# A change to a kernel

A Trainium2 kernel in raw Bass. Each change is traced through the code before it is run; then its result is given, and at the end why.

## The inputs

The reference program's inputs, by name, type and shape:

~~~text
x: float32 [16, 56, 128]
ctx_1024: float32 [16, 1500, 128]
mask_BxSxS2_ik1: int32 [16, 56, 1500]
g_xattn: float32 [2]
g_ffn: float32 [2]
L0_xattn_Wq: float32 [128, 128]
L0_xattn_bq: float32 [128]
L0_xattn_Wk: float32 [128, 128]
L0_xattn_bk: float32 [128]
L0_xattn_Wv: float32 [128, 128]
L0_xattn_bv: float32 [128]
L0_xattn_Wo: float32 [128, 128]
L0_xattn_bo: float32 [128]
L0_ffn_gate_w: float32 [128, 8]
L0_ffn_w1: float32 [8, 128, 512]
L0_ffn_b1: float32 [8, 512]
L0_ffn_w2: float32 [8, 512, 128]
L0_ffn_b2: float32 [8, 128]
L1_xattn_wq_kernel: float32 [128, 128]
L1_xattn_wq_bias: float32 [128]
L1_xattn_wk_kernel: float32 [128, 128]
L1_xattn_wk_bias: float32 [128]
L1_xattn_wv_kernel: float32 [128, 128]
L1_xattn_wv_bias: float32 [128]
L1_xattn_wo_kernel: float32 [128, 128]
L1_xattn_wo_bias: float32 [128]
L1_ffn_gate_W: float32 [128, 8]
L1_ffn_W1: float32 [8, 128, 64]
L1_ffn_b1: float32 [8, 64]
L1_ffn_W2: float32 [8, 64, 128]
L1_ffn_b2: float32 [8, 128]
L1_ffn_Ws1: float32 [128, 64]
L1_ffn_bs1: float32 [64]
L1_ffn_Ws2: float32 [64, 128]
L1_ffn_bs2: float32 [128]
L1_ffn_route_scale: float32 []
~~~

## The kernel

This version passes the check below. Parts that the changes do not touch are left out, as marked.

~~~python
from contextlib import ExitStack
import concourse.bass as bass
from concourse import mybir
ALU = mybir.AluOpType
ACT = mybir.ActivationFunctionType
AX = mybir.AxisListType
F32 = mybir.dt.float32
F16 = mybir.dt.float16
I32 = mybir.dt.int32
LAYERS = 2
B, S, D, S2 = 16, 56, 128, 1500
H = 16
HD = D // H
PAIRS = H // 2
PR = 2 * HD
G = B // 2
T = 2 * S
NB = LAYERS * B
KT, KP = 12, 125
CH, CW = 3, 500
KPC = CW // KP
KW = 128
VW = PR + 1
MASK0 = 3 * PR
SHIFT0 = MASK0 + S
ROWS = SHIFT0 + 2
SHIFT0_L0 = 3 * PR
ROWS_L0 = SHIFT0_L0 + 2
HALF = 64
HP = PAIRS // 2
SHW = CW // 2
RING = 4
NMAX = CH * PAIRS
MAXES_PER_KT = NMAX // KT
E_LAG = 3
AV_LAG = E_LAG + 2
QK_SCALE = 4.0
EXP_SCALE = 1.0 / (QK_SCALE * QK_SCALE * float(HD) ** 0.5)
BIG = 32768.0
EPS = 1e-5
E0, F0C = 8, 4
E1, F1 = 8, 64
NE = 8
COLS = {}
# ... lines 45 to 50 left out
NCOLS = _at
BO, GX, GF, RS, NBC = 0, 2 * D, 2 * D + 2, 2 * D + 4, 2 * D + 5
def has_k(s):
    return -1 <= s <= NB - 2
def has_v(s):
    return 0 <= s <= NB - 1
def has_m(s):
    return 0 <= s <= NB - 1
def has_q(s):
    return s % 2 == 1 and -1 <= s <= NB - 3
def has_a(s):
    return s % 2 == 1 and 3 <= s <= NB + 1
def has_f(s):
    return s % 2 == 0 and 4 <= s <= NB + 2
def has_end(s):
    return s % 2 == 1 and 5 <= s <= NB + 3
def has_mask(s):
    return s == 4 or s % 2 == 0 and B <= s <= NB - 4
def is_batch(n):
    return 0 <= n < NB
def layer_of(n):
    return n // B
def tile_at(kt, lag):
    return (1, kt - lag) if kt >= lag else (2, kt - lag + KT)
def kv_uses(s):
    uses = []
    if has_k(s):
        uses += [(2, "k0", 1), (4, "k1", 1), (6, "k2", 1)]
    if has_v(s):
        uses += [(8, "v0", 1), (9, "v1", 1), (10, "v2", 1)]
    return uses
def fh_uses(s):
    uses = []
    if has_q(s):
        uses += [(4, "qT", 2), (5 if s < 0 else 6, "q", 1)]
    if has_a(s):
        uses += [(10, "h0", 1), (11, "h1", 1)]
    if has_f(s) and layer_of(s - 3) == 0:
        uses += [(e - 2, f"h{e}", 1) for e in range(2, 8)]
    return uses
def fy_uses(s):
    uses = []
    if has_m(s - 1):
        uses.append((0, "ct", 1))
    if has_end(s):
        uses += [(1, "y2", 0), (2, "y3", 1), (4, "yb", 1)]
    if is_batch(s - 2):
        uses.append((5, "sum", 1))
    if has_a(s):
        uses += [(7, "y", 1), (9, "xT", 1), (10, "lg", 1)]
    if has_f(s):
        uses += [(7, "gT", 1)] + [(10, "y0", 0), (10, "y1", 1)]
    return sorted(uses, key=lambda u: u[0])
def issued_before(uses, s, kt):
    if kt > 0:
        return [(0, u[1]) for u in uses(s) if u[0] == kt - 1]
    return [(1, u[1]) for u in uses(s - 1) if u[0] == KT - 1]
def experts_of(i):
    e = 4 * (i // 2) + i % 2
    return e, e + 2
def columns_of(e):
    return slice(D * (e % 4), D * (e % 4 + 1))
def before(uses, s, freed=False):
    return sum(u[2] if freed else 1 for t in range(-1, s) for u in uses(t))
def upto(uses, s, name, freed=False):
    n = before(uses, s, freed)
    for u in uses(s):
        n += u[2] if freed else 1
        if u[1] == name:
            return n
    raise KeyError((s, name))
def links(s):
    n = 0
    if has_m(s - 1):
        n += 2
    if has_q(s):
        n += 2
    if has_a(s):
        n += 2 + (layer_of(s - 2) == 0)
    if has_f(s):
        n += 6 + 3 * (layer_of(s - 3) == 1)
    return n
def pool_links(s):
    n = 0
    if has_q(s):
        n += 3
    if is_batch(s - 2):
        n += 1
    if has_a(s):
        n += 2
    if has_end(s):
        n += 3
    return n
def opens_layer(n):
    return n in (B, B + 1)
def b_total(n, c):
    return sum(96 if layer_of(t) == 0 else 80 if opens_layer(t) and c == CH - 1 else 64 for t in range(n + 1))
def q_total(n):
    return sum(192 if layer_of(t) == 0 else 112 if opens_layer(t) else 96 for t in range(n + 1))
def qexp_total(n):
    return sum(32 if layer_of(t) == 0 else 16 for t in range(n % 2, n + 1, 2))
def pair_at(n, m):
    c, i = divmod(m, PAIRS)
    return (c, HP * (i % 2) + i // 2) if layer_of(n) == 0 else (c, i)
class Step:
    def __init__(self, s):
        self.s = s
    def at(self, f):
        return f(self.s)
STEPS = range(-1, NB + 4)
def run_steps(step):
    for s in STEPS:
        step(Step(s))
def build(nc, x, ctxT, mask, wpack, bqrow, bcast, wo, bvc, w1_0, w2_0, b2_0, w1_1, w2_1, b2_1, ws2, bs1, out):
    with ExitStack() as ctx:
        def sb(name, shape, dt=F32):
            return ctx.enter_context(nc.sbuf_tensor(name, shape, dt))
        def ps(name, shape):
            return ctx.enter_context(nc.psum_tensor(name, shape, F32))
        def sem(name):
            return ctx.enter_context(nc.semaphore(name))
        W = sb("W", [128, NCOLS])
        def w(name):
            a, b = COLS[name]
            return W[:, a:b]
# ... lines 176 to 195 left out
        X = sb("X", [T, G * D])
        C = sb("C", [128, S2])
        Chi = sb("Chi", [128, 2, S2], F16)
        Clo = sb("Clo", [128, 2, S2], F16)
        Whi = sb("Whi", [128, LAYERS, 2, D], F16)
        Wlo = sb("Wlo", [128, LAYERS, 2, D], F16)
# ... lines 202 to 204 left out
        kop = sb("kop", [128, 2, PAIRS, S2], F16)
        qmax = sb("qmax", [128, 2, PAIRS, 2, S], F16)
        qexp = sb("qexp", [128, 2, PAIRS, 2, S], F16)
        V = sb("V", [128, 2, KT, PAIRS, VW])
        P = sb("P", [128, RING, PAIRS * T])
# ... lines 210 to 224 left out
        keepT = sb("keepT", [1, T])
        qhi = sb("qhi", [128, T], F16)
        qlo = sb("qlo", [128, T], F16)
        mx = sb("mx", [T, 2, CH, PAIRS])
        m8 = sb("m8", [T, PAIRS])
        cc = sb("cc", [T, 2, 2, HP], F16)
        ct = sb("ct", [2 * PAIRS, T], F16)
        OM = sb("OM", [128, 2, 2 * T])
        rden = sb("rden", [128, 2 * T])
        ON = sb("ON", [128, 2, 2, 2, S])
        XF = sb("XF", [T, D])
# ... lines 236 to 248 left out
        HR = sb("HR", [128, E0 * F0C, T])
        ysc = sb("ysc", [T, 2, 4, D])
        acc = sb("acc", [T, 2, D])
        pMX = ps("pMX", [128, 2, 512])
        pST = ps("pST", [128, 2, 512])
        pO = ps("pO", [128, 512])
        pKV = ps("pKV", [128, 512])
# ... lines 256 to 259 left out
        init_c = sem("init_c")
        init_chi = sem("init_chi")
        chi_done = sem("chi_done")
        ctx_split = sem("ctx_split")
# ... lines 264 to 272 left out
        qexp_in = [sem("qexp_in0"), sem("qexp_in1")]
# ... lines 274 to 277 left out
        kv_ready, kv_free = sem("kv_ready"), sem("kv_free")
        mx_ready, max_done = sem("mx_ready"), sem("max_done")
        cc_ready = sem("cc_ready")
        st_ready, exp_done = sem("st_ready"), sem("exp_done")
# ... lines 282 to 295 left out
        def apart(eng):
            eng.sem_inc(passed, 1)
        def groups(f):
            return lambda s: sum(f(t) for t in range(-1, s))
        q_count, a_count, f_count, end_count = groups(has_q), groups(has_a), groups(has_f), groups(has_end)
        mask_count = groups(lambda t: has_q(t) and t + 1 >= B)
        def xg(g):
            return X[:, D * (g % G):D * (g % G + 1)]
# ... lines 304 to 456 left out
        def _(pool):
# ... lines 458 to 477 left out
            def links_before(s):
                return sum(pool_links(t) for t in range(-1, s))
            def low_part(st, c):
                if not has_k(st.s):
                    return
                cols = slice(c * CW, (c + 1) * CW)
                pool.wait_ge(kv_free, st.at(lambda s: upto(kv_uses, s, f"k{c}", True)))
                apart(pool)
                if st.s >= 0:
                    pool.wait_ge(kop_in[c], b_total(st.s, c))
                    apart(pool)
                nc.gpsimd.tensor_copy(khi[:, cols], kfull[:, c, :]).then_inc(khi_done, 1)
                pool.wait_ge(khi_done, st.at(lambda s: CH * (s + 1) + c + 1))
                nc.gpsimd.tensor_tensor(klo[:, cols], kfull[:, c, :], khi[:, cols], ALU.subtract).then_inc(klo_done, 1)
            def mask_part(st, c):
                if has_q(st.s) and st.s + 1 >= B:
                    cols = slice(c * CW, (c + 1) * CW)
                    pool.wait_ge(kop_in[c], b_total(st.s, c))
                    apart(pool)
                    nc.gpsimd.tensor_copy(maskop[:, cols], maskraw[:, cols]).then_inc(maskop_done, 1)
            def step(st):
                s = st.s
                linked = [0]
                def link(ins):
                    linked[0] += 1
                    ins.then_inc(pool_link, 1)
                    pool.wait_ge(pool_link, links_before(s) + linked[0])
# ... lines 505 to 562 left out
                if s <= NB - 3:
                    for c in range(CH):
# ... lines 565 to 568 left out
                        if s >= 0:
                            pool.wait_ge(kv_ready, st.at(lambda s: upto(kv_uses, s, f"v{c}")))
                            apart(pool)
                        nc.gpsimd.tensor_copy(Chi[:, s % 2, cols], C[:, cols]).then_inc(chi_done, 1)
                        pool.wait_ge(chi_done, st.at(lambda s: CH * (s + 1) + c + 1))
                        nc.gpsimd.tensor_tensor(Clo[:, s % 2, cols], C[:, cols], Chi[:, s % 2, cols], ALU.subtract
                                                ).then_inc(ctx_split, 1)
            run_steps(step)
        @block.scalar
        def _(act):
            act.wait_ge(c_in, 16)
            for c in range(CH):
                cols = slice(c * CW, (c + 1) * CW)
                nc.scalar.activation(Chi[:, 0, cols], C[:, cols], ACT.Copy).then_inc(init_chi, 1)
            act.wait_ge(w_in, 112)
            nc.scalar.activation(gains[:, :], bc[:, GX:GX + 4], ACT.Tanh).then_inc(init_a, 1)
            act.wait_ge(init_v, 7)
            def exps(st, kt, h):
                back, tile = tile_at(kt, E_LAG)
                if not is_batch(st.s - back):
                    return
                slot = tile % RING
                act.wait_ge(st_ready, st.at(lambda s: 2 * (KT * (s - back) + tile) + h + 1))
                if h == 0 and (st.s > back or tile >= RING):
                    act.wait_ge(av_done, st.at(lambda s: KT * (s - back) + tile - RING + 1))
                nc.scalar.activation(P[0:KP, slot, h * 4 * T:(h + 1) * 4 * T], pST[0:KP, h, 0:4 * T], ACT.Exp,
                                     scale=EXP_SCALE).then_inc(exp_done, 1)
            def step(st):
                s = st.s
                for kt in range(KT):
                    exps(st, kt, 0)
                    for use in [u[1] for u in kv_uses(s) if u[0] == kt]:
                        c = int(use[1])
                        act.wait_ge(kv_ready, st.at(lambda s: upto(kv_uses, s, use)))
                        if use[0] == "k":
                            if s >= 0:
                                act.wait_ge(klo_done, st.at(lambda s: CH * s + c + 1))
                            nc.scalar.activation(kfull[:, c, :], pKV[:, 0:CW], ACT.Identity,
                                                 bias=bkp[:, 0:1] if s + 1 < B else w("bk1"), scale=1.0).then_inc(kv_free, 1)
                        else:
                            if s >= 2:
                                act.wait_ge(av_done, st.at(lambda s: KT * (s - 1)))
                            nc.scalar.activation(
                                V[0:KP, s % 2, 4 * c:4 * c + 4, :, 0:PR].rearrange("k t p i -> k (t p) i"),
                                pKV[0:KP, :].rearrange("k (m i) -> k m i", i=PR), ACT.Copy).then_inc(kv_free, 1)
                    exps(st, kt, 1)
                    if kt == 0 and has_q(s) and s + 1 >= B:
                        act.wait_ge(mask_done, st.at(lambda s: mask_count(s) + 1))
                        nc.scalar.activation(masksink, maskraw[:, :], ACT.Copy, accum_out=masksum[:, :]
                                             ).then_inc(masksum_done, 1)
                    if kt == 11 and has_a(s):
                        act.wait_ge(logit_done, st.at(lambda s: a_count(s) + 1))
                        if layer_of(s - 2) == 0:
                            nc.scalar.activation(ge[:, :], lg[:, :], ACT.Exp, bias=lneg[:, :], scale=1.0
                                                 ).then_inc(gexp_done, 1)
                        else:
                            nc.scalar.activation(ge[:, :], lg[:, :], ACT.Exp, scale=-1.0).then_inc(gexp_done, 1)
                    if kt == 8 and has_f(s):
                        act.wait_ge(fh_free, st.at(lambda s: before(fh_uses, s + 1, True)))
                        if layer_of(s - 3) == 0:
                            for half in (HR[:, 0:E0 * F0C // 2, :], HR[:, E0 * F0C // 2:, :]):
                                nc.scalar.activation(half, half, ACT.Gelu).then_inc(gelu_done, 1)
                        else:
                            nc.scalar.activation(HR[:, 0:4, :], HR[:, 0:4, :], ACT.Gelu).then_inc(gelu_done, 1)
                            nc.scalar.activation(HR[0:F1, 4, :], HR[0:F1, 4, :], ACT.Gelu).then_inc(gelu_done, 1)
            run_steps(step)
        @block.vector
        def _(dve):
            nc.vector.memset(qmax[:, :, :, :, :].rearrange("p b r j q -> p (b r j q)"), 0.0).then_inc(init_v, 1)
            Vf = V[:, :, :, :, :].rearrange("k b t p i -> k (b t p) i")
            nc.vector.memset(Vf[:, :, PR:PR + 1], 1.0).then_inc(init_v, 1)
# ... lines 640 to 650 left out
            for l in range(LAYERS):
                for m in range(2):
                    a = COLS[("wk", "wv")[m] + str(l)][0]
                    kv, hi, lo = W[:, a:a + D], Whi[:, l, m, :], Wlo[:, l, m, :]
                    if l == 0 and m == 0:
                        kv = kv.rearrange("d (r h p) -> d h r p", r=PR, h=2)
                        hi, lo = (x_.rearrange("d (h r p) -> d h r p", r=PR, h=2) for x_ in (hi, lo))
                    nc.vector.tensor_copy(hi, kv).then_inc(init_c, 1)
                    dve.wait_ge(init_c, 4 * l + 2 * m + 1)
                    nc.vector.tensor_tensor(lo, kv, hi, ALU.subtract).then_inc(init_c, 1)
# ... lines 661 to 669 left out
            def late_constants():
                nc.vector.memset(ones[:, :], 1.0).then_inc(init_l, 1)
                nc.vector.memset(gate[:, NE:NE + 1], 1.0).then_inc(init_l, 1)
                ig = ident[:, :].rearrange("p (g i) -> p g i", g=4)
                for k, (a, b) in enumerate(((0, HD), (HD, PR), (PR, PR + 1))):
                    nc.vector.tensor_reduce(rowmask[:, k:k + 1], ig[:, :, a:b], AX.XY, ALU.add).then_inc(init_l, 1)
                dve.wait_ge(init_l, 5)
                dve.wait_ge(wo_in, 16 * 8)
                dve.wait_ge(init_a, 1)
                for j in range(2):
                    for l in range(LAYERS):
                        for r in range(2):
                            nc.vector.tensor_scalar(bvm[:, l, r, j, :], ones[:, 0:S], rowmask[:, j:j + 1],
                                                    bvE[:, l, r:r + 1], ALU.mult, ALU.mult).then_inc(init_l, 1)
                    nc.vector.tensor_scalar(headmask[:, :, j, :], ones[:, :].rearrange("p (r q) -> p r q", r=2),
                                            rowmask[:, j:j + 1], rowmask[:, 2:3], ALU.mult, ALU.add).then_inc(init_l, 1)
                for l in range(LAYERS):
                    nc.vector.tensor_scalar(tbo[:, l, :], bc[0:T, BO + l * D:BO + (l + 1) * D], gains[0:T, l:l + 1], None,
                                            ALU.mult).then_inc(init_l, 1)
                dve.wait_ge(init_l, 17)
            def links_before(s):
                return sum(links(t) for t in range(-1, s))
            def step(st):
                s = st.s
                linked = [0]
                def link(ins, alone=False):
                    linked[0] += 1
                    k = linked[0]
                    ins.then_inc(dve_link, 1)
                    dve.wait_ge(dve_link, st.at(lambda s: links_before(s) + k))
                    if alone:
                        apart(dve)
                def ready(sem_, uses, back, name):
                    dve.wait_ge(sem_, st.at(lambda s: upto(uses, s - back, name)))
                def freed(sem_, uses, back, name):
                    dve.wait_ge(sem_, st.at(lambda s: upto(uses, s - back, name, True)))
# ... lines 706 to 775 left out
                def shares(kt):
                    p = ge if layer_of(s - 3) == 0 else gp
                    if kt == 1:
                        dve.wait_ge(gexp_done, a_count(s))
                        if layer_of(s - 3) == 1:
                            link(nc.vector.tensor_scalar(g1[:, :], ge[:, :], 1.0, None, ALU.add))
                            link(nc.vector.reciprocal(g2[:, :], g1[:, :]))
                            link(nc.vector.tensor_scalar(gp[:, :], g2[:, :], bc[0:T, RS:RS + 1], None, ALU.mult))
                    if kt == 2:
                        link(nc.vector.max(out=top[:, :], in_=p[:, :]))
                    if kt == 3:
                        link(nc.vector.memset(top[:, 2:8], -1.0e30))
                        link(nc.vector.match_replace(out=rest[:, :], in_to_replace=top[:, :], in_values=p[:, :], imm_value=0.0))
                    if kt == 4:
                        link(nc.vector.tensor_tensor(gden[:, :], top[:, 0:1], top[:, 1:2], ALU.add))
                        link(nc.vector.tensor_tensor(gsp[:, :], p[:, :], rest[:, :], ALU.subtract))
                    if kt == 5:
                        link(nc.vector.reciprocal(grd[:, :], gden[:, :]))
                        nc.vector.tensor_scalar(gate[:, 0:NE], gsp[:, :], grd[:, :], None, ALU.mult).then_inc(gate_done, 1)
                if s == 3:
                    dve.wait_ge(f_in, 16 * 5)
                for kt in range(KT):
                    if s == 2 and kt == 2:
                        late_constants()
                    if kt == 0 and has_m(s - 1):
                        dve.wait_ge(max_done, st.at(lambda s: NMAX * s))
                        link(nc.vector.tensor_reduce(m8[:, :], mx[:, (s - 1) % 2, :, :].rearrange("t c p -> t p c"), AX.X, ALU.max))
                        if s > 1:
                            dve.wait_ge(fy_ready, st.at(lambda s: upto(fy_uses, s - 1, "ct")))
                        mh = m8[:, :].rearrange("t (h p) -> t h p", h=2)
# ... lines 806 to 812 left out
                    if kt == AV_LAG and is_batch(s - 2):
                        dve.wait_ge(av_done, st.at(lambda s: KT * (s - 1)))
                        if s >= 4:
                            dve.wait_ge(on_done, st.at(lambda s: s - 3))
# ... lines 817 to 819 left out
                    if has_m(s):
                        m = MAXES_PER_KT * kt
                        dve.wait_ge(mx_ready, st.at(lambda s: NMAX * s + m + 1))
                        c, p = pair_at(s, m)
                        nc.vector.tensor_reduce(mx[:, s % 2, c, p:p + 1], pMX[0:T, 0, 0:CW], AX.X, ALU.max
                                                ).then_inc(max_done, 1)
                    if has_m(s):
                        m = MAXES_PER_KT * kt + 1
                        dve.wait_ge(mx_ready, st.at(lambda s: NMAX * s + m + 1))
                        c, p = pair_at(s, m)
                        nc.vector.tensor_reduce(mx[:, s % 2, c, p:p + 1], pMX[0:T, 1, 0:CW], AX.X, ALU.max
                                                ).then_inc(max_done, 1)
                    if has_f(s):
                        shares(kt)
                    if has_end(s) and kt == 11:
                        dve.wait_ge(ysum_done, end_count(s) + 1)
                        dve.wait_ge(fy_free, upto(fy_uses, s, "yb", True))
                        g = 2 + layer_of(s - 4)
                        nc.vector.scalar_tensor_tensor(out=xg((s - 5) // 2), in0=acc[:, 1, :],
# ... lines 839 to 854 left out
        def _(pe):
            pe.wait_ge(init_v, 9)
            pe.wait_ge(init_p, 12)
            def score_operands(n, tile):
                b = n % 2
                if tile == 0:
                    pe.wait_ge(qexp_in[b], qexp_total(n))
                    pe.wait_ge(shift_in, 32 * (n + 1))
                return b, slice(tile * KP, tile * KP + (KW if tile < KT - 1 else KP))
            def score_half(st, kt, h):
                back, tile = tile_at(kt, E_LAG)
                n = st.s - back
                if not is_batch(n) or layer_of(n) == 0:
                    return
                b, keys = score_operands(n, tile) if h == 0 else (n % 2, slice(tile * KP, tile * KP + (KW if tile < KT - 1 else KP)))
                pe.wait_ge(exp_done, 2 * (KT * n + tile) + h - 1)
                for i in range(4):
                    p = 4 * h + i
                    mm = nc.tensor.matmul(pST[0:keys.stop - keys.start, h, i * T:(i + 1) * T],
                                          kop[0:ROWS, b, p, keys],
                                          qexp[0:ROWS, b, p, :, :].rearrange("r j q -> r (j q)"),
                                          start=True, stop=True)
                mm.then_inc(st_ready, 1)
            def score_rows(st, kt):
                back, tile = tile_at(kt, E_LAG)
                n = st.s - back
                if not is_batch(n) or layer_of(n) == 1:
                    return
                b, keys = score_operands(n, tile)
                if n > 0 or tile > 0:
                    pe.wait_ge(exp_done, 2 * (KT * n + tile))
                for i in range(HP):
                    for h in range(2):
                        rows = slice(HALF * h, HALF * h + ROWS_L0)
                        mm = nc.tensor.matmul(pST[0:keys.stop - keys.start, h, i * T:(i + 1) * T],
                                              kop[rows, b, i, keys],
                                              qexp[rows, b, i, :, :].rearrange("r j q -> r (j q)"),
                                              start=True, stop=True)
                        if i == HP - 1:
                            mm.then_inc(st_ready, 1)
            def weigh(st, kt):
                back, last = tile_at(kt, AV_LAG)
                if not is_batch(st.s - back) or last % 2 == 0:
                    return
                b = (st.s - back) % 2
                if last == 1:
                    pe.wait_ge(kv_free, st.at(lambda s: upto(kv_uses, s - back, "v2", True)))
                    if st.s > back:
                        pe.wait_ge(o_free, st.at(lambda s: s - back))
                for tile in (last - 1, last):
                    for r in range(2):
                        pe.wait_ge(exp_done, st.at(lambda s: 2 * (KT * (s - back) + tile) + r + 1))
                        for g in range(4):
                            p = 4 * r + g
                            mm = nc.tensor.matmul(pO[32 * g:32 * g + VW, r * T:(r + 1) * T],
                                                  V[0:KP, b, tile, p, :], P[0:KP, tile % RING, p * T:(p + 1) * T],
                                                  start=(tile == 0 and r == 0), stop=(tile == KT - 1),
                                                  skip_group_check=True)
                    mm.then_inc(av_done, 1)
            def max_scores(st, m):
                n, b = st.s, st.s % 2
                c, p = pair_at(n, m)
                if m == 0:
                    pe.wait_ge(qmax_in, q_total(n))
                if m % PAIRS == 0:
                    pe.wait_ge(kop_in[c], b_total(n, c))
                if n > 0 or m > 1:
                    pe.wait_ge(max_done, NMAX * n + m - 1)
                if layer_of(n) == 0:
                    h, i = divmod(p, HP)
                    rows, slot = slice(HALF * h, HALF * h + SHIFT0_L0), i
                else:
                    rows, slot = slice(0, SHIFT0), p
                nc.tensor.matmul(pMX[0:T, m % 2, 0:CW], qmax[rows, b, slot, :, :].rearrange("r j q -> r (j q)"),
                                 kop[rows, b, slot, c * CW:(c + 1) * CW], start=True, stop=True).then_inc(mx_ready, 1)
            def step(st):
                s = st.s
                if s == 3:
                    pe.wait_ge(init_l, 17)
                    pe.wait_ge(f_in, 16 * 5)
                if s == 4:
                    pe.wait_ge(f2_in, 16 * 3)
                def free(sem_, uses, name):
                    first = before(uses, s) == 0 and uses(s)[0][1] == name
                    if not first:
                        def n(s):
                            u = [x for x in uses(s) if x[1] == name][0]
                            return upto(uses, s, name, True) - u[2]
                        pe.wait_ge(sem_, st.at(n))
                def early(use):
                    return use in ("y0", "y1")
                def small(use):
                    free(fy_free, fy_uses, use)
                    if use == "sum":
                        pe.wait_ge(o_free, st.at(lambda s: s - 1))
                        mm = nc.tensor.matmul(pFY[:, 0:2 * T], sel[:, :], OM[:, s % 2, :], start=True, stop=True)
                    elif use == "y":
                        pe.wait_ge(on_done, st.at(lambda s: s - 1))
                        l = layer_of(s - 2)
                        for r in range(2):
                            for j in range(2):
                                mm = nc.tensor.matmul(pFY[0:T, 0:D], ON[:, r, j, :, :].rearrange("p b q -> p (b q)"), woE[:, l, r, :],
                                                      start=(r == 0 and j == 0), stop=(r == 1 and j == 1))
                    elif use == "xT":
                        pe.wait_ge(xnf_done, st.at(lambda s: a_count(s) + 1))
                        mm = nc.tensor.transpose(pFY[:, 0:T], xnf[:, :], ident[0:T, 0:T])
                    elif use == "lg":
                        mm = nc.tensor.matmul(pFY[0:T, 0:NE], xnfT[:, :], w(f"gate{layer_of(s - 2)}"),
                                              start=True, stop=True)
                    elif use == "gT":
                        pe.wait_ge(gate_done, st.at(lambda s: f_count(s) + 1))
                        mm = nc.tensor.transpose(pFY[0:NE + 1, 0:T], gate[:, :], ident[0:T, 0:T])
                    elif use == "ct":
                        pe.wait_ge(cc_ready, st.at(lambda s: s))
                        mm = nc.tensor.transpose(pFY[0:2 * PAIRS, 0:T // 2].bitcast(F16),
                                                 cc[:, :, :, :].rearrange("t h i p -> t (h i p)"), ident16[0:T, 0:T])
                    elif use == "yb":
                        l = layer_of(s - 4)
                        if l == 1:
                            nc.tensor.matmul(pFY[0:T, 0:D], HR[0:F1, 4, :], ws2b[:, :], start=True, stop=False)
                        mm = nc.tensor.matmul(pFY[0:T, 0:D], gateT[:, :], b2x[:, l, :], start=(l == 0), stop=True)
                    else:
                        if use == "y0":
                            if s == 4:
                                pe.wait_ge(f3_in, 32)
                            pe.wait_ge(gelu_done, st.at(lambda s: 2 * f_count(s) + 1))
                        if use == "y2":
                            pe.wait_ge(gelu_done, 2 * f_count(s))
                        l = layer_of(s - 4 if s % 2 else s - 3)
                        i = int(use[1])
                        if l == 1 and i % 2:
                            pe.wait_ge(fy_ready, upto(fy_uses, s, f"y{i - 1}"))
                        for e in experts_of(i):
                            o = pFY[0:T, columns_of(e)]
                            if l == 0:
                                for c in range(F0C):
                                    mm = nc.tensor.matmul(o, HR[:, F0C * e + c, :], w2a[:, e, c, :],
                                                          start=(c == 0), stop=(c == F0C - 1))
                            else:
                                half = slice(F1 * (e % 2), F1 * (e % 2 + 1))
                                mm = nc.tensor.matmul(o, HR[half, e // 2, :], w2b[half, e // 2, :],
                                                      start=True, stop=True)
                    mm.then_inc(fy_ready, 1)
                for kt in range(KT):
                    m0 = MAXES_PER_KT * kt
                    together = has_m(s) and layer_of(s) == 0
                    apart_ = has_m(s) and layer_of(s) == 1
                    late = kt in (1, 7)
                    experts = [u[1] for u in fy_uses(s) if u[0] == kt and early(u[1])]
                    if together:
                        max_scores(st, m0)
                        max_scores(st, m0 + 1)
                    if not experts:
                        score_rows(st, kt)
                    if apart_ and not late:
                        max_scores(st, m0)
                    weigh(st, kt)
                    if experts:
                        small("y0")
                        if apart_:
                            max_scores(st, m0 + 1)
                        small("y1")
                        score_rows(st, kt)
                    score_half(st, kt, 0)
                    if apart_ and late:
                        max_scores(st, m0)
                    for use in [u[1] for u in kv_uses(s) if u[0] == kt]:
                        c = int(use[1])
                        free(kv_free, kv_uses, use)
                        if use[0] == "k":
                            if s == -1:
                                pe.wait_ge(init_c, 4 * LAYERS + c + 1)
                            else:
                                pe.wait_ge(ctx_split, st.at(lambda s: CH * s + c + 1))
                            b, l, cols = (s + 1) % 2, layer_of(s + 1), slice(c * CW, (c + 1) * CW)
                            for i, (m, x_) in enumerate(((Whi, Chi), (Whi, Clo), (Wlo, Chi))):
                                mm = nc.tensor.matmul(pKV[:, 0:CW], m[:, l, 0, :], x_[:, b, cols],
                                                      start=(i == 0), stop=(i == 2))
                        else:
                            l = layer_of(s)
                            for i in range(KPC):
                                cols = slice((KPC * c + i) * KP, (KPC * c + i + 1) * KP)
                                for k, (x_, m) in enumerate(((Chi, Whi), (Chi, Wlo), (Clo, Whi))):
                                    mm = nc.tensor.matmul(pKV[0:KP, i * D:(i + 1) * D], x_[:, s % 2, cols], m[:, l, 1, :],
                                                          start=(k == 0), stop=(k == 2))
                        mm.then_inc(kv_ready, 1)
                    if apart_ and not experts:
                        max_scores(st, m0 + 1)
                    score_half(st, kt, 1)
                    for use in [u[1] for u in fy_uses(s) if u[0] == kt and not early(u[1])]:
                        small(use)
                    for use in [u[1] for u in fh_uses(s) if u[0] == kt]:
                        free(fh_free, fh_uses, use)
                        if use == "qT":
                            pe.wait_ge(xnq_done, st.at(lambda s: q_count(s) + 1))
                            nc.tensor.transpose(pFH[:, 0:T], xnq[:, :], ident[0:T, 0:T])
                            nc.tensor.transpose(pFH[0:1, 128:128 + T], keep[:, :], ident[0:T, 0:T]).then_inc(fh_ready, 1)
                        elif use == "q":
                            l = layer_of(s + 1)
# ... lines 1054 to 1057 left out
                            nc.tensor.matmul(pFH[:, 0:T], bq, keepT[:, :],
                                             start=False, stop=True).then_inc(fh_ready, 1)
                        else:
                            e = int(use[1:])
# ... lines 1062 to 1072 left out
                            else:
                                mm = nc.tensor.matmul(pFH[0:F1, 0:T], w("ws1"), xnfT[:, :], start=True, stop=True)
                            mm.then_inc(fh_ready, 1)
            run_steps(step)
def kernel(**inputs):
# ... lines 1078 to 1080 left out
    def arr(name):
        return np.asarray(inputs[name])
    def pairs_last(a):
        return a.reshape(a.shape[:-1] + (PAIRS, PR)).swapaxes(-1, -2).reshape(a.shape)
# ... lines 1085 to 1111 left out
    for name, a in arrays.items():
        a = np.ascontiguousarray(a)
        given[f"in_{name}"] = a
        args.append(nc.dram_tensor(f"in_{name}", a.shape, mybir.dt.from_np(a.dtype), kind="ExternalInput").ap())
    args.append(nc.dram_tensor("out_0", (B * S, D), F32, kind="ExternalOutput").ap())
# ... lines 1117 to 1120 left out
~~~

## The check

Each version is built for the chip and then run in the instruction-level simulator with its race detector on. The run must end, and the outputs must be finite and agree with the reference within bounds. A version can fail by a data race, a semaphore race, a deadlock, NaN or inf, wrong values, a read of memory that it has not written, or a refusal by the build. The simulator fills memory that was never written with NaN and refuses most reads of bytes that still belong to an earlier tile.

## Change 1, to the kernel above

~~~diff
--- before.py
+++ after.py
@@ -149,9 +149,6 @@
     return sum(192 if layer_of(t) == 0 else 112 if opens_layer(t) else 96 for t in range(n + 1))
 def qexp_total(n):
     return sum(32 if layer_of(t) == 0 else 16 for t in range(n % 2, n + 1, 2))
-def pair_at(n, m):
-    c, i = divmod(m, PAIRS)
-    return (c, HP * (i % 2) + i // 2) if layer_of(n) == 0 else (c, i)
 class Step:
     def __init__(self, s):
         self.s = s
@@ -595,8 +592,7 @@
                                      scale=EXP_SCALE).then_inc(exp_done, 1)
             def step(st):
                 s = st.s
-                for kt in range(KT):
-                    exps(st, kt, 0)
+                def evacuate(kt):
                     for use in [u[1] for u in kv_uses(s) if u[0] == kt]:
                         c = int(use[1])
                         act.wait_ge(kv_ready, st.at(lambda s: upto(kv_uses, s, use)))
@@ -611,7 +607,16 @@
                             nc.scalar.activation(
                                 V[0:KP, s % 2, 4 * c:4 * c + 4, :, 0:PR].rearrange("k t p i -> k (t p) i"),
                                 pKV[0:KP, :].rearrange("k (m i) -> k m i", i=PR), ACT.Copy).then_inc(kv_free, 1)
+                for kt in range(KT):
+                    side_by_side = has_m(s) and layer_of(s) == 0
+                    if has_f(s) and kt == 10:
+                        evacuate(kt)
+                    exps(st, kt, 0)
+                    if not side_by_side and not (has_f(s) and kt == 10):
+                        evacuate(kt)
                     exps(st, kt, 1)
+                    if side_by_side and not (has_f(s) and kt == 10):
+                        evacuate(kt)
                     if kt == 0 and has_q(s) and s + 1 >= B:
                         act.wait_ge(mask_done, st.at(lambda s: mask_count(s) + 1))
                         nc.scalar.activation(masksink, maskraw[:, :], ACT.Copy, accum_out=masksum[:, :]
@@ -623,7 +628,7 @@
                                                  ).then_inc(gexp_done, 1)
                         else:
                             nc.scalar.activation(ge[:, :], lg[:, :], ACT.Exp, scale=-1.0).then_inc(gexp_done, 1)
-                    if kt == 8 and has_f(s):
+                    if kt == 9 and has_f(s):
                         act.wait_ge(fh_free, st.at(lambda s: before(fh_uses, s + 1, True)))
                         if layer_of(s - 3) == 0:
                             for half in (HR[:, 0:E0 * F0C // 2, :], HR[:, E0 * F0C // 2:, :]):
@@ -792,6 +797,11 @@
                     if kt == 5:
                         link(nc.vector.reciprocal(grd[:, :], gden[:, :]))
                         nc.vector.tensor_scalar(gate[:, 0:NE], gsp[:, :], grd[:, :], None, ALU.mult).then_inc(gate_done, 1)
+                def largest(m):
+                    c, i = divmod(m, PAIRS)
+                    p = HP * (1 - m % 2) + i // 2 if layer_of(s) == 0 else i
+                    nc.vector.tensor_reduce(mx[:, s % 2, c, p:p + 1], pMX[0:T, m % 2, 0:CW], AX.X, ALU.max
+                                            ).then_inc(max_done, 1)
                 if s == 3:
                     dve.wait_ge(f_in, 16 * 5)
                 for kt in range(KT):
@@ -820,15 +830,11 @@
                     if has_m(s):
                         m = MAXES_PER_KT * kt
                         dve.wait_ge(mx_ready, st.at(lambda s: NMAX * s + m + 1))
-                        c, p = pair_at(s, m)
-                        nc.vector.tensor_reduce(mx[:, s % 2, c, p:p + 1], pMX[0:T, 0, 0:CW], AX.X, ALU.max
-                                                ).then_inc(max_done, 1)
+                        largest(m)
                     if has_m(s):
                         m = MAXES_PER_KT * kt + 1
                         dve.wait_ge(mx_ready, st.at(lambda s: NMAX * s + m + 1))
-                        c, p = pair_at(s, m)
-                        nc.vector.tensor_reduce(mx[:, s % 2, c, p:p + 1], pMX[0:T, 1, 0:CW], AX.X, ALU.max
-                                                ).then_inc(max_done, 1)
+                        largest(m)
                     if has_f(s):
                         shares(kt)
                     if has_end(s) and kt == 11:
@@ -855,43 +861,32 @@
         def _(pe):
             pe.wait_ge(init_v, 9)
             pe.wait_ge(init_p, 12)
+            def keys_of(tile):
+                return slice(tile * KP, min(tile * KP + KW, S2))
             def score_operands(n, tile):
-                b = n % 2
                 if tile == 0:
-                    pe.wait_ge(qexp_in[b], qexp_total(n))
+                    pe.wait_ge(qexp_in[n % 2], qexp_total(n))
                     pe.wait_ge(shift_in, 32 * (n + 1))
-                return b, slice(tile * KP, tile * KP + (KW if tile < KT - 1 else KP))
             def score_half(st, kt, h):
                 back, tile = tile_at(kt, E_LAG)
                 n = st.s - back
-                if not is_batch(n) or layer_of(n) == 0:
+                if not is_batch(n):
                     return
-                b, keys = score_operands(n, tile) if h == 0 else (n % 2, slice(tile * KP, tile * KP + (KW if tile < KT - 1 else KP)))
-                pe.wait_ge(exp_done, 2 * (KT * n + tile) + h - 1)
-                for i in range(4):
-                    p = 4 * h + i
+                if h == 0:
+                    score_operands(n, tile)
+                b, keys = n % 2, keys_of(tile)
+                if n > 0 or tile > 0:
+                    pe.wait_ge(exp_done, 2 * (KT * n + tile) + h - 1)
+                for i in range(HP):
+                    if layer_of(n) == 0:
+                        rows, slot = slice(HALF * h, HALF * h + ROWS_L0), i
+                    else:
+                        rows, slot = slice(0, ROWS), HP * h + i
                     mm = nc.tensor.matmul(pST[0:keys.stop - keys.start, h, i * T:(i + 1) * T],
-                                          kop[0:ROWS, b, p, keys],
-                                          qexp[0:ROWS, b, p, :, :].rearrange("r j q -> r (j q)"),
+                                          kop[rows, b, slot, keys],
+                                          qexp[rows, b, slot, :, :].rearrange("r j q -> r (j q)"),
                                           start=True, stop=True)
                 mm.then_inc(st_ready, 1)
-            def score_rows(st, kt):
-                back, tile = tile_at(kt, E_LAG)
-                n = st.s - back
-                if not is_batch(n) or layer_of(n) == 1:
-                    return
-                b, keys = score_operands(n, tile)
-                if n > 0 or tile > 0:
-                    pe.wait_ge(exp_done, 2 * (KT * n + tile))
-                for i in range(HP):
-                    for h in range(2):
-                        rows = slice(HALF * h, HALF * h + ROWS_L0)
-                        mm = nc.tensor.matmul(pST[0:keys.stop - keys.start, h, i * T:(i + 1) * T],
-                                              kop[rows, b, i, keys],
-                                              qexp[rows, b, i, :, :].rearrange("r j q -> r (j q)"),
-                                              start=True, stop=True)
-                        if i == HP - 1:
-                            mm.then_inc(st_ready, 1)
             def weigh(st, kt):
                 back, last = tile_at(kt, AV_LAG)
                 if not is_batch(st.s - back) or last % 2 == 0:
@@ -903,7 +898,7 @@
                         pe.wait_ge(o_free, st.at(lambda s: s - back))
                 for tile in (last - 1, last):
                     for r in range(2):
-                        pe.wait_ge(exp_done, st.at(lambda s: 2 * (KT * (s - back) + tile) + r + 1))
+                        pe.wait_ge(exp_done, 2 * (KT * (st.s - back) + tile) + r + 1)
                         for g in range(4):
                             p = 4 * r + g
                             mm = nc.tensor.matmul(pO[32 * g:32 * g + VW, r * T:(r + 1) * T],
@@ -913,18 +908,18 @@
                     mm.then_inc(av_done, 1)
             def max_scores(st, m):
                 n, b = st.s, st.s % 2
-                c, p = pair_at(n, m)
+                c, i = divmod(m, PAIRS)
                 if m == 0:
                     pe.wait_ge(qmax_in, q_total(n))
-                if m % PAIRS == 0:
+                if i == 0:
                     pe.wait_ge(kop_in[c], b_total(n, c))
                 if n > 0 or m > 1:
                     pe.wait_ge(max_done, NMAX * n + m - 1)
                 if layer_of(n) == 0:
-                    h, i = divmod(p, HP)
-                    rows, slot = slice(HALF * h, HALF * h + SHIFT0_L0), i
+                    h = 1 - m % 2
+                    rows, slot = slice(HALF * h, HALF * h + SHIFT0_L0), i // 2
                 else:
-                    rows, slot = slice(0, SHIFT0), p
+                    rows, slot = slice(0, SHIFT0), i
                 nc.tensor.matmul(pMX[0:T, m % 2, 0:CW], qmax[rows, b, slot, :, :].rearrange("r j q -> r (j q)"),
                                  kop[rows, b, slot, c * CW:(c + 1) * CW], start=True, stop=True).then_inc(mx_ready, 1)
             def step(st):
@@ -941,6 +936,29 @@
                             u = [x for x in uses(s) if x[1] == name][0]
                             return upto(uses, s, name, True) - u[2]
                         pe.wait_ge(sem_, st.at(n))
+                def project(kt):
+                    for use in [u[1] for u in kv_uses(s) if u[0] == kt]:
+                        c = int(use[1])
+                        free(kv_free, kv_uses, use)
+                        if use[0] == "k":
+                            if s == -1:
+                                pe.wait_ge(init_c, 4 * LAYERS + c + 1)
+                            else:
+                                pe.wait_ge(ctx_split, st.at(lambda s: CH * s + c + 1))
+                            b, l, cols = (s + 1) % 2, layer_of(s + 1), slice(c * CW, (c + 1) * CW)
+                            for i, (m, x_) in enumerate(((Whi, Chi), (Whi, Clo), (Wlo, Chi))):
+                                mm = nc.tensor.matmul(pKV[:, 0:CW], m[:, l, 0, :], x_[:, b, cols],
+                                                      start=(i == 0), stop=(i == 2))
+                        else:
+                            l = layer_of(s)
+                            for i in range(KPC):
+                                first = (KPC * c + i) * KP
+                                rows = min(KW, S2 - first)
+                                cols = slice(first, first + rows)
+                                for k, (x_, m) in enumerate(((Chi, Whi), (Chi, Wlo), (Clo, Whi))):
+                                    mm = nc.tensor.matmul(pKV[0:rows, i * D:(i + 1) * D], x_[:, s % 2, cols], m[:, l, 1, :],
+                                                          start=(k == 0), stop=(k == 2))
+                        mm.then_inc(kv_ready, 1)
                 def early(use):
                     return use in ("y0", "y1")
                 def small(use):
@@ -1001,46 +1019,34 @@
                     apart_ = has_m(s) and layer_of(s) == 1
                     late = kt in (1, 7)
                     experts = [u[1] for u in fy_uses(s) if u[0] == kt and early(u[1])]
-                    if together:
-                        max_scores(st, m0)
-                        max_scores(st, m0 + 1)
-                    if not experts:
-                        score_rows(st, kt)
-                    if apart_ and not late:
-                        max_scores(st, m0)
-                    weigh(st, kt)
                     if experts:
+                        if has_m(s):
+                            max_scores(st, m0)
+                        weigh(st, kt)
+                        project(kt)
                         small("y0")
+                        if has_m(s):
+                            max_scores(st, m0 + 1)
+                        small("y1")
+                        score_half(st, kt, 0)
+                        score_half(st, kt, 1)
+                    elif together:
+                        for h in range(2):
+                            max_scores(st, m0 + h)
+                            score_half(st, kt, h)
+                        weigh(st, kt)
+                        project(kt)
+                    else:
+                        if apart_ and not late:
+                            max_scores(st, m0)
+                        weigh(st, kt)
+                        score_half(st, kt, 0)
+                        if apart_ and late:
+                            max_scores(st, m0)
+                        project(kt)
                         if apart_:
                             max_scores(st, m0 + 1)
-                        small("y1")
-                        score_rows(st, kt)
-                    score_half(st, kt, 0)
-                    if apart_ and late:
-                        max_scores(st, m0)
-                    for use in [u[1] for u in kv_uses(s) if u[0] == kt]:
-                        c = int(use[1])
-                        free(kv_free, kv_uses, use)
-                        if use[0] == "k":
-                            if s == -1:
-                                pe.wait_ge(init_c, 4 * LAYERS + c + 1)
-                            else:
-                                pe.wait_ge(ctx_split, st.at(lambda s: CH * s + c + 1))
-                            b, l, cols = (s + 1) % 2, layer_of(s + 1), slice(c * CW, (c + 1) * CW)
-                            for i, (m, x_) in enumerate(((Whi, Chi), (Whi, Clo), (Wlo, Chi))):
-                                mm = nc.tensor.matmul(pKV[:, 0:CW], m[:, l, 0, :], x_[:, b, cols],
-                                                      start=(i == 0), stop=(i == 2))
-                        else:
-                            l = layer_of(s)
-                            for i in range(KPC):
-                                cols = slice((KPC * c + i) * KP, (KPC * c + i + 1) * KP)
-                                for k, (x_, m) in enumerate(((Chi, Whi), (Chi, Wlo), (Clo, Whi))):
-                                    mm = nc.tensor.matmul(pKV[0:KP, i * D:(i + 1) * D], x_[:, s % 2, cols], m[:, l, 1, :],
-                                                          start=(k == 0), stop=(k == 2))
-                        mm.then_inc(kv_ready, 1)
-                    if apart_ and not experts:
-                        max_scores(st, m0 + 1)
-                    score_half(st, kt, 1)
+                        score_half(st, kt, 1)
                     for use in [u[1] for u in fy_uses(s) if u[0] == kt and not early(u[1])]:
                         small(use)
                     for use in [u[1] for u in fh_uses(s) if u[0] == kt]:
~~~

### Trace

1. The diff, hunk by hunk.
- `pair_at` is removed.
- ACT: `evacuate(kt)` (pKV, kv_ready, kv_free) gets three positions; Gelu on HR moves from kt 8 to kt 9.
- DVE: `largest(m)` replaces two reductions (pMX, mx, max_done).
- PE: `keys_of`; `score_operands` returns nothing; `score_half` takes both layers (pST, st_ready, exp_done); `score_rows` goes; `weigh` drops `st.at`.
- PE: `max_scores` maps odd and even m to halves differently.
- PE: `project(kt)`, with 128 stationary columns for V (Chi, Clo, pKV).
- PE: the order inside a kt is rewritten for three cases.

2. Pair mapping. PE in layer 0: `h = 1 - m % 2`, slot `i // 2`, so pair HP*h + i//2. DVE: `p = HP * (1 - m % 2) + i // 2`, the same. m=0 gives pair 4, m=1 pair 0, m=6 pair 7, m=7 pair 3, so all eight pairs of each chunk are covered. Layer 1 uses p=i on both. The PSUM bank is m%2 on both engines. The printed lines hold no other user of `pair_at`.

3. Does pMX stay ordered? m waits `NMAX * n + m - 1`, which includes the reduction of m-2, the previous user of that bank. DVE waits mx_ready of m+1. In layer 0 bank 0 always takes rows from 64 and bank 1 rows from 0, so no bank mixes row tiles there.

4. Score waits. With G = KT*n + tile, the last exp of half 0 makes exp_done 2(G-1)+1 = 2G-1, and that of half 1 makes it 2G. `2 * (KT * n + tile) + h - 1` gives exactly these. For n=0, tile 0 the guard skips the wait. The removed wait of 2G covered both halves; each call now touches only bank h, which only exp h reads, so the narrower wait suffices.

5. Do row tiles collide in pST? In layer 0 bank h receives only rows from 64*h. Score 0 (rows 0, pST 0) may overlap max m0 (rows 64, pMX 0); score 1 (rows 64, pST 1) may overlap max m0+1 (rows 0, pMX 1). The banks differ. The Trainium skill's PSUM page warns of different row tiles in one bank; here none share. At the layer change the exp wait separates the uses.

6. Score operands. `score_operands` runs at h == 0, and half 1 follows on the in-order PE queue, so qexp_in and shift_in are still waited at tile 0. Rows HALF*h to +50 match the old `score_rows`. `keys_of(11)` is 1375 to 1500, 125 wide; `keys_of(10)` is 1250 to 1378. Both match the old slices. st_ready still rises 2 per tile, half 0 first, as exps expects.

7. V with 128 columns. v0, i=3: first 375, columns 375 to 503, three into chunk 1. v2, i=3: 1375 to 1500, 125 rows. Output pKV[0:128] is one bank; ACT reads only `pKV[0:KP, :]`, so the additional rows are not used.

8. Could the three columns be overwritten meanwhile? Pool writes chunk c of Chi[:, s % 2] in step s only after `kv_ready ... v{c}`; chunk 1 therefore waits for v1, which PE issues after v0 and completes in program order. Clo follows chi_done. Is the data there? The k projections of step s-1 waited `ctx_split` for every chunk of the same batch, and for s=0 init_c for all three. Both directions are ordered.

9. Queue order between ACT and PE at a kt with layer-0 maxima. PE: max, score 0, max, score 1, weigh, project. ACT: exps 0, exps 1, evacuate. v1 at kt 9 waits kv_free of v0, given in ACT's kt 8 after exps that need scores already issued. No cycle. In the else case PE does score 0, project, score 1, and ACT does exps 0, evacuate, exps 1. `side_by_side` equals `together`.

10. The expert kt, 10 on even s from 4. PE: max m0, weigh, project(v2), y0, max m0+1, y1, scores. ACT evacuates first, then exps. v2 needs v1 freed in ACT's kt 9, before Gelu. y0 waits `gelu_done` 2f+1, given at the end of ACT's kt 9, which needs PE only up to kt 9 and fh_free. The fh uses of an even s end at kt 5; DVE's release lines (from_fh, hidden) are left out, but kt 9 is later than the kt 8 that worked.

11. Does DVE close a cycle at kt 10? max 21 waits max_done of 20 within the batch, that is m=19, reduced in kt 9. DVE then needs only y0 finished, which needs Gelu. Should from_fy wait for y1 first, y1 does not need m=20. Closed either way.

12. Weigh and ring. Weigh at kt 10 takes tiles 4 and 5, scored at kt 7 and 8. Exp of tile t at kt t+3 needs tile t-4, weighed at kt t+1 or t+2, earlier in PE order even where weigh now follows the scores. kt 0 weighs tiles 6 and 7 of two steps back; also earlier. Could the moved weigh miss V? `kv_free ... v2` stays at last == 1.

13. Step s=16 mixes layer-0 scores of batch 15 with layer-1 maxima in the else case. score_half picks rows by layer_of(n), so batch 15 uses 50 rows. At kt 3, tile 0's wait on shift_in now has max m0 before it and max m0+1 after; layer 1 already had that order with the same ct at kt 0. The late lines that refill kop and qmax are left out; st_ready and mx_ready keep their counts, and both maxima of a kt still precede score 1 in layer-0 steps.

14. HR after the move: y2 waits `gelu_done` 2f in the next odd step, and y0 waits its own count. No reader of Gelu output loses its wait.

15. Forecast: no fault was found. The riskiest new access is the three-column overrun into the next chunk of Chi and Clo, closed by Pool's `kv_ready` wait on v{c} and the earlier ctx_split waits. The residual risk lies in unprinted refill waits that may have leaned on the old PE order. The version is expected to pass.

Verdict before the run: it passes the check (chance of passing: 86 in 100).

### Result

The version passed the check. It also gave the right result on a Trainium2 chip.

## Why change 1 passed

A near version failed with a data race:

~~~text
PsumBankConflict: PSUM bank conflict (core 0): DVE READ(pMX) and the earlier PE WRITE(pMX) both use PSUM bank 0, partitions 0-31, and nothing orders them: the earlier instruction is PE instruction #16 and engine DVE is only synchronized with PE instructions through #15.
Prior Instruction I-9762 :  PE Matmult out=[dt.float32@pMX_set+250:[[1024, 112], [1, 250]]] in=[dt.float16@kop_set+250:[[24000, 48], [1, 250]], dt.float16@qmax_set:[[1792, 48], [1, 112]]] start_tensor_calc=True stop_tensor_calc=True tile_size=(64, 128) tile_position=(0, 0) 
[cut]
~~~

From that version to this one (the hunks that bear on the fault; 8 others are left out):

~~~diff
--- before.py
+++ after.py
@@ -805,10 +800,7 @@
                 def largest(m):
                     c, i = divmod(m, PAIRS)
-                    if layer_of(s) == 0:
-                        to = mx[:, s % 2, 2 * c + m % 2, :].rearrange("t (h p) -> t h p", h=2)[:, :, i // 2:i // 2 + 1]
-                        of = pMX[0:T, :, CW // 2 * (m % 2):CW // 2 * (m % 2 + 1)]
-                    else:
-                        to, of = mx[:, s % 2, c, i:i + 1], pMX[0:T, m % 2, 0:CW]
-                    nc.vector.tensor_reduce(to, of, AX.X, ALU.max).then_inc(max_done, 1)
+                    p = HP * (1 - m % 2) + i // 2 if layer_of(s) == 0 else i
+                    nc.vector.tensor_reduce(mx[:, s % 2, c, p:p + 1], pMX[0:T, m % 2, 0:CW], AX.X, ALU.max
+                                            ).then_inc(max_done, 1)
                 if s == 3:
                     dve.wait_ge(f_in, 16 * 5)
@@ -939,14 +917,10 @@
                     pe.wait_ge(max_done, NMAX * n + m - 1)
                 if layer_of(n) == 0:
-                    part = slice(CW // 2 * (m % 2), CW // 2 * (m % 2 + 1))
-                    keys = slice(c * CW + part.start, c * CW + part.stop)
-                    for h in range(2):
-                        rows = slice(HALF * h, HALF * h + SHIFT0_L0)
-                        mm = nc.tensor.matmul(pMX[0:T, h, part], qmax[rows, b, i // 2, :, :].rearrange("r j q -> r (j q)"),
-                                              kop[rows, b, i // 2, keys], start=True, stop=True)
-                    mm.then_inc(mx_ready, 1)
+                    h = 1 - m % 2
+                    rows, slot = slice(HALF * h, HALF * h + SHIFT0_L0), i // 2
                 else:
-                    nc.tensor.matmul(pMX[0:T, m % 2, 0:CW], qmax[0:SHIFT0, b, i, :, :].rearrange("r j q -> r (j q)"),
-                                     kop[0:SHIFT0, b, i, c * CW:(c + 1) * CW], start=True, stop=True).then_inc(mx_ready, 1)
+                    rows, slot = slice(0, SHIFT0), i
+                nc.tensor.matmul(pMX[0:T, m % 2, 0:CW], qmax[rows, b, slot, :, :].rearrange("r j q -> r (j q)"),
+                                 kop[rows, b, slot, c * CW:(c + 1) * CW], start=True, stop=True).then_inc(mx_ready, 1)
             def step(st):
                 s = st.s
~~~

The easiest place to break was the hand-over of pMX between PE and DVE, because `max_scores` lets PE run one m ahead: `pe.wait_ge(max_done, NMAX * n + m - 1)` covers the reduction of m-2 only, and m=0 and m=1 of batch 0 wait for none. That is enough only if m and m+1 use different banks. Writer `pMX[0:T, m % 2, 0:CW]` and reader `pMX[0:T, m % 2, 0:CW]` keep it so.

In layer 0 the near version split a chunk by columns: each m wrote `pMX[0:T, h, part]` for both h, and DVE read `pMX[0:T, :, ...]`. The wait was the same. The printed write starts at pMX+250 and reads kop+250 over 48 rows: m=1, h=0, chunk 0 of an even batch by the kop offset, and probably batch 0, since PE instruction #16 is so early. The read is likely m=0's reduction, ordered through #15, with #16 the next matmul. Their columns differ, but both use bank 0.

The deciding rule is in the message and in the Trainium skill's PSUM page: TensorE writes and VectorE reads must be ordered per bank and quadrant, and disjoint columns collide too. That page reports such pairs raising an error on trn2; no chip run of the near version is shown.

The trace in hindsight. The forecast was right. Step 3 decided it: bank m%2 is shared only by m and m+2, and the wait covers m-2. Recounted: m=21 at kt 10 waits for 20 reductions of its batch, the last m=19; V's fourth column group in v0 spans 375 to 503, three columns past 500; tile t-4 is weighed at kt t+1 or t+2. Step 8 rests partly on left-out initialisation of Clo, steps 10 and 11 on from_fh, hidden and from_fy, and step 13 on unseen refill waits. The pass settles step 15's doubt about those waits for the checker, and the chip run gave the right values.

To carry over. When a change redistributes matmul outputs over PSUM banks, recount how many groups the producer may run ahead under its wait, and check that the groups in flight and the one being read never share a bank and quadrant, even at disjoint columns.
